# Pairwise rescheduling of the first layer norm in the two-layer graph kernel, with new scratch memory, split input loads and earlier adjacency loads

A Trainium2 kernel in raw Bass, reviewed for correctness before it was run.

## The reference

~~~python
import numpy as np
import jax
import jax.numpy as jnp
def _softmax(x, axis=-1):
    return jax.nn.softmax(x, axis=axis)
def _gelu(x):
    return jax.nn.gelu(x, approximate=True)
def _silu(x):
    return jax.nn.silu(x)
def _sigmoid(x):
    return jax.nn.sigmoid(x)
def _layernorm(x, axis=-1, eps=1e-05):
    m = jnp.mean(x, axis=axis, keepdims=True)
    v = jnp.var(x, axis=axis, keepdims=True)
    return (x - m) / jnp.sqrt(v + eps)
def _scatter_add(tgt, idx, src, axis=0):
    return tgt.at[idx].add(src)
def _segment_sum(src, seg, n):
    return jax.ops.segment_sum(src, seg, n)
kernel_name = 'mk_adj_preln_d2_adj_r2_0a3ae3'
def setup_inputs(seed: int=0):
    np.random.seed(seed)
    _w = jnp.asarray
    def _rec_inputs():
        import jax
        import jax.numpy as jnp
        _gk = jax.random.key(seed)
        x = -9.806e-05 + 1 * jax.random.normal(jax.random.fold_in(_gk, 1), (4096, 64), jnp.float32)
        _a = jax.random.bernoulli(jax.random.fold_in(_gk, 2), 0.000976562, (4096, 4096))
        _a = jnp.logical_or(_a, jnp.swapaxes(_a, -1, -2))
        _a = jnp.logical_or(_a, jnp.eye(4096, dtype=bool))
        adj = _a.astype(jnp.int32)
        return (x, adj)
    x, adj = _rec_inputs()
    def _L0_gnn_setup():
        import jax, jax.numpy as jnp
        import numpy as np
        ALPHA = 0.2
        NEG_BIG = -9000000000000000.0
        key = jax.random.key(seed)
        k1, k2, k3, k4, k5 = jax.random.split(key, 5)
        N, M, F_in, F_out = (4096, 4096, 64, 64)
        item_embs = jax.random.normal(k1, (N, F_in), dtype=jnp.float32)
        entity_embs = jax.random.normal(k2, (M, F_in), dtype=jnp.float32)
        adj = jax.random.randint(k3, (N, M), 0, 2, dtype=jnp.int32)
        W = jax.random.normal(k4, (F_in, F_out), dtype=jnp.float32)
        a = jax.random.normal(k5, (2 * F_out, 1), dtype=jnp.float32)
        return {'item_embs': item_embs, 'entity_embs': entity_embs, 'adj': adj, 'W': W, 'a': a}
    _L0_gnn_all = _L0_gnn_setup()
    _L0_gnn_in = {k: v for k, v in _L0_gnn_all.items() if k in ('entity_embs', 'W', 'a')}
    del _L0_gnn_all
    def _L1_gnn_setup():
        import jax, jax.numpy as jnp
        import numpy as np
        N = 8192
        D = 64
        key = jax.random.key(seed)
        kx, ka = jax.random.split(key)
        x = jax.random.normal(kx, (N, D), dtype=jnp.float32)
        adj = jax.random.randint(ka, (N, N), 0, 2, dtype=jnp.int32)
        return {'x': x, 'adj': adj}
    _L1_gnn_all = _L1_gnn_setup()
    _L1_gnn_in = {k: v for k, v in _L1_gnn_all.items() if k in ()}
    del _L1_gnn_all
    return {'x': x, 'adj': adj, 'L0_gnn_entity_embs': _L0_gnn_in['entity_embs'], 'L0_gnn_W': _L0_gnn_in['W'], 'L0_gnn_a': _L0_gnn_in['a']}
def reference(x, adj, L0_gnn_entity_embs, L0_gnn_W, L0_gnn_a):
    import jax
    import jax.numpy as jnp
    def _L0_gnn_ref(item_embs, entity_embs, adj, W, a):
        import jax, jax.numpy as jnp
        import numpy as np
        ALPHA = 0.2
        NEG_BIG = -9000000000000000.0
        F_out = W.shape[1]
        Wh = item_embs @ W
        We = entity_embs @ W
        a1 = a[:F_out, 0]
        a2 = a[F_out:, 0]
        scores = (Wh @ a1)[:, None] + (We @ a2)[None, :]
        e = jnp.where(scores > 0, scores, ALPHA * scores)
        e = jnp.where(adj > 0, e, NEG_BIG)
        attention = jax.nn.softmax(e, axis=1)
        entity_emb_weighted = attention @ entity_embs
        h_prime = entity_emb_weighted + item_embs
        return jax.nn.elu(h_prime)
    def _L1_gnn_ref(x, adj):
        import jax, jax.numpy as jnp
        import numpy as np
        N = 8192
        D = 64
        a = (adj == 1).astype(x.dtype)
        return jnp.matmul(a, x) + x
    h = jnp.maximum(_layernorm(x, axis=-1), 0.0)
    x = x + _L0_gnn_ref(h, L0_gnn_entity_embs, adj, L0_gnn_W, L0_gnn_a)
    h = jnp.maximum(_layernorm(x, axis=-1), 0.0)
    x = x + _L1_gnn_ref(h, adj)
    return x
_drawn_inputs = setup_inputs
def setup_inputs(seed=0):
    import zlib
    import numpy as np
    out = dict(_drawn_inputs(seed))
    spreads = {}
    factors = {}
    for name, (base, spread) in spreads.items():
        noise = np.random.default_rng([zlib.crc32(name.encode()), seed]).standard_normal(out[name].shape)
        drawn = base * np.exp(spread * noise) if base else spread * noise
        out[name] = jnp.asarray(drawn.astype(out[name].dtype))
    for name, factor in factors.items():
        out[name] = (out[name] * factor).astype(out[name].dtype)
    return out
~~~

## The kernel before

This version passed the check below.

Parts that the change does not touch are left out, as marked.

~~~python
from contextlib import ExitStack
import concourse.bass as bass
from concourse import mybir
P = 128
F32 = mybir.dt.float32
BF16 = mybir.dt.bfloat16
FP8 = mybir.dt.float8e4
I32 = mybir.dt.int32
U16 = mybir.dt.uint16
ALU = mybir.AluOpType
ACT = mybir.ActivationFunctionType
X = mybir.AxisListType.X
ALPHA = 0.2
EPS = 1e-5
HALF = 512
SUB = HALF // P
HALVES = (1, 1, 2, 2, 2)
CHUNK = 2048
RING = 23
YS = 4
KC = 32
STEPS = 18
SHIFT = 13
BASE = 6
ROUND = 1.5 * 2.0 ** 23
FLOOR = 16.0
ORDER = ((0, 0), (0, 1), (1, 0), (1, 1), (2, 0), (2, 1), (3, 0), (3, 1),
# ... lines 28 to 30 left out
PIECE_AT = (78, 82, 87, 91, 96, 100, 105, 109, 114, 118, 122, 126, 130, 134, 138, 142, 146, 150, 154)
PIECES = len(PIECE_AT)
VISITS = (1, 3, 5, 7)
OPENS = (0, 2, 4, 6, 8, 10, 12, 14)
PART_AT = (116, 120, 150)
EDGES = 4
RINGED = 16
def graph_layers(nc, adj_t, xt, ent, w_t, a_cols, eye, out, N, M, D):
    NB = len(HALVES)
    NH = N // HALF
    NP = NH // 2
    NT = M // P
    IT = N // P
    NQ = NT // 4
    first = [sum(HALVES[:b]) for b in range(NB + 1)]
    chunk0 = [f * NQ for f in first]
    NC = chunk0[NB]
    STEPS_ALL = NB * NT
# ... lines 49 to 54 left out
    def step_of(p):
        b = block_of(p)
        return b * NT + (p - chunk0[b]) * tiles(b)
    def step_past(p):
        return step_of(p) + tiles(block_of(p))
    def landed_at(q):
        n = max(0, int((q - 8) * 2.2) - 3) if q < 32 else 0
        return max(n, step_past(q - RING) + 5) if q >= RING else n
    def sum_at(b, k):
        n = landed_at(chunk0[b] + (k + 1) * HALVES[b] - 1) + 1
        return max(n, read_at(b - 1) + 2) if b >= 2 else n
    def read_at(b):
        return sum_at(b, NQ - 1) + 1
    SROWS = [(8,), (14, 18), (13, 15), (13, 15)]
    TURN = [max(read_at(b + 1) - b * NT + d, SROWS[b][-1] + 3) for b, d in ((0, 2), (1, 2), (2, 1), (3, 1))]
    LARGEST = [t + 2 for t in TURN]
    SHIFTS = [t + 3 for t in TURN]
    VROWS = [SHIFTS[0] + 2, SHIFTS[1] + 1, SHIFTS[2] + 1, SHIFTS[3] + 1]
    FIN = [dict(den=1, inv=2, bc=3, t=5, e=6, c=8, xc=9, sq=10, var=11, vs=12, h=15, hi=16, r=18, mid=19, lo=21)]
    FIN += [dict(den=1, inv=2, bc=3, t=4, e=4, c=6, xc=7, sq=7, var=8, vs=9, h=11, hi=11, r=12, mid=12, lo=14)
            ] * (NB - 2)
    LONE_AT = 6
    ctx = ExitStack()
    with ctx:
        def sb(name, shape, dt):
            return ctx.enter_context(nc.sbuf_tensor(name, shape, dt))
        def ps(name, shape, dt=F32):
            return ctx.enter_context(nc.psum_tensor(name, shape, dt))
        def sem(name):
            return ctx.enter_context(nc.semaphore(name))
        am = sb("am", [P, RING, CHUNK], BF16)
        edge = sb("edge", [P, EDGES, 2 * CHUNK], FP8)
        part = sb("part", [P, NP, HALF], F32)
        yp = sb("yp", [P, YS, 2 * HALF], F32)
        s8b = sb("s8b", [P, 2, 2 * HALF], F32)
        vx = sb("vx", [P, 2, 2 * HALF], BF16)
# ... lines 91 to 162 left out
        def gather(v):
            p = ORDER[v][0]
            return pb[:, 3] if v <= VISITS[-1] else (pb[:, 3], pa[:, 0], pa[:, 1], pb[:, 1])[p]
        def bank_s(b, i):
            return (rowp, turned)[i]
        def bank_t(b, i):
            return (turned, rowp)[i]
        ld_w = sem("ld_w")
        ld_eye = sem("ld_eye")
        ld_ent = sem("ld_ent")
        ld_x = sem("ld_x")
        landed = [sem(f"landed{k}") for k in range(RING)]
        edges_in = [sem(f"edges_in{v}") for v in range(len(ORDER))]
        out_done = sem("out_done")
        consts = sem("consts")
        zeroed = sem("zeroed")
        eyeb_ready = sem("eyeb_ready")
        dve_chain = sem("dve_chain")
# ... lines 181 to 245 left out
        def lanes(b):
            return slice(first[b] % 2 * D, first[b] % 2 * D + HALVES[b] * D)
        def pair(b):
            return first[b] // 2
        def natural(b):
            at = slice(first[b] * SUB, first[b + 1] * SUB)
            return rs[:, 0:HALVES[b] * SUB * D].rearrange("p (t d) -> p t d", d=D), at
        OWN = [v for v, (p, j) in enumerate(ORDER) if j // 2 == p]
        def own_at(v):
            return PIECE_AT[v] - 2
        block = ctx.enter_context(nc.Block())
        @block.sync
        def _(sp):
            sp.dma_start(enta[:], ent).then_inc(ld_ent, 16)
            sp.dma_start(mats[:], eye).then_inc(ld_eye, 16)
            sp.dma_start(xs[:], xt).then_inc(ld_x, 16)
            for p in range(NP):
                sp.wait_ge(out_ready, p + 1)
                sp.dma_start(out[p], yp[:, p, 0:HALF]).then_inc(out_done, 16)
            sp.wait_ge(out_done, 16 * NP)
        @block.gpsimd
        def _(pool):
            g = nc.gpsimd
            steps = [0]
            def link(ins):
                steps[0] += 1
                ins.then_inc(pool_chain, 1)
                pool.wait_ge(pool_chain, steps[0])
            def load(q):
                if q == 18:
                    pool.wait_ge(m2_ready, 1)
                if q == 22:
                    pool.wait_ge(wrow_ps, 1)
                if q >= RING:
                    pool.wait_ge(y_made, step_past(q - RING))
                pool.dma_start(am[:, q % RING], adj_t[q]).then_inc(landed[q % RING], 16)
            def load_edges(v):
                p, j = ORDER[v]
                if v >= RINGED:
                    pool.wait_ge(y_made, step_past(ring_chunk(v)))
                elif v >= EDGES:
                    pool.wait_ge(piece_done, v - EDGES + 1)
# ... lines 288 to 296 left out
            g.iota(krow[:], [[1, KC]], base=0, channel_multiplier=0,
                   allow_small_or_imprecise_dtypes=True).then_inc(consts, 1)
            for k in range(P // KC):
                link(g.iota(wk[k * KC:(k + 1) * KC], [[0, 1]], base=1, channel_multiplier=1,
                            allow_small_or_imprecise_dtypes=True))
            g.tensor_scalar(wk[:], wk[:], float(STEPS), 0.0, ALU.mult, ALU.add).then_inc(consts, 1)
            g.memset(onesf[:], 1.0).then_inc(consts, 1)
            g.memset(onesb[:], 1.0).then_inc(consts, 1)
            g.memset(unit[:], 1.0).then_inc(consts, 1)
# ... lines 306 to 310 left out
            for q in range(4):
                load(q)
            pool.wait_ge(w1_sb, 1)
            g.tensor_tensor(w8[:], onesf[:], w1c[:].to_broadcast([P, P]), ALU.mult).then_inc(w8_ready, 1)
            pool.wait_ge(ld_eye, 16)
            link(g.tensor_tensor(w8s[:], w1c[:].to_broadcast([P, 2]), mean2, ALU.mult))
            g.tensor_scalar(w8s[:], w8s[:], float(D), 0.0, ALU.mult, ALU.add).then_inc(w8_ready, 1)
            def spread_out(p):
                pool.wait_ge(var0_sb, p + 1)
                link(g.tensor_scalar(rstd0[:, p], rstd0[:, p], 1.0, EPS, ALU.mult, ALU.add))
                link(g.tensor_tensor(rstd0[:, p], rstd0[:, p], mhalf[:], ALU.pow))
                g.tensor_tensor(yp[:, p].rearrange("p (t k) -> p t k", k=P),
                                eyef.unsqueeze(1).to_broadcast([P, 2 * SUB, P]),
                                rstd0[:, p].unsqueeze(2).to_broadcast([P, 2 * SUB, P]), ALU.mult).then_inc(sd_ready, 1)
            for q in range(4, 8):
                load(q)
            for p in range(NP):
                spread_out(p)
                for q in range(8 + 2 * p, 10 + 2 * p):
                    load(q)
            pool.wait_ge(esum_sb, 1)
            def third(k, dst):
                return g.tensor_tensor(dst, esp[:, 0], eyef[:, k:k + 1].to_broadcast([P, D + 1]), ALU.mult)
            w = 2 * (D + 1)
            link(g.tensor_tensor(ta[:, 0:w], ta[:, 0:w], ta[:, w:2 * w], ALU.add))
            link(g.tensor_tensor(esum[:, 0], ta[:, 0:D + 1], ta[:, D + 1:w], ALU.add))
# ... lines 337 to 350 left out
            def own(w):
                p, j = ORDER[w]
                at = j % 2 * HALF
                pool.wait_ge(eyeb_ready, 1)
                pool.wait_ge(edges_in[w], 32 if p == 0 else 16)
                for i in range(SUB):
                    e = edges(w)[:, i, at + i * P:at + (i + 1) * P]
                    g.tensor_tensor(e, e, eyeb[:], ALU.add, saturate=False).then_inc(own_ready, 1)
            def edges_at(v):
                if v >= RINGED:
                    return max(116 + 3 * (v - RINGED), step_past(ring_chunk(v)))
                return PIECE_AT[v - EDGES] + 5 if v >= EDGES else PIECE_AT[v] - 16
            q, v = 16, 0
            for n in range(STEPS_ALL):
                b, jt = n // NT, n % NT
                while q < NC and (q < RING or step_past(q - RING) <= n):
                    load(q)
                    q += 1
                while v < len(ORDER) and edges_at(v) <= n:
                    load_edges(v)
                    v += 1
                if b >= 1 and jt == FIN[b - 1]["vs"] + 1:
                    deviations(b - 1)
                for w in OWN:
                    if w < PIECES and n == own_at(w):
                        own(w)
            for w in range(v, len(ORDER)):
# ... lines 378 to 380 left out
            deviations(NB - 1)
            for w in OWN[6:]:
                own(w)
        @block.scalar
        def _(act):
            sc = nc.scalar
            act.dma_start(wt_sb[:], w_t).then_inc(ld_w, 16)
            act.dma_start(a_sb[:], a_cols).then_inc(ld_w, 16)
            act.wait_ge(wrow_ps, 1)
            sc.copy(wrow[:], turned[:, 0:D]).then_inc(wrow_sb, 1)
            sc.activation(w1c[:], turned[:, D:D + 1], ACT.Copy, scale=1 - ALPHA).then_inc(w1_sb, 1)
            act.wait_ge(ld_eye, 16)
            sc.copy(eyeb[:], eyef).then_inc(eyeb_ready, 1)
            def s_rows(b, h):
                i = h - first[b]
                act.wait_ge(srow_ps, h + 1)
                if b >= 2 and i == 0:
                    act.wait_ge(y_made, (b - 1) * NT)
                sc.copy(s8b[:, b % 2, i * HALF:(i + 1) * HALF], bank_s(b, i)).then_inc(s8_ready, 1)
            def v_rows(b, h):
                i = h - first[b]
                act.wait_ge(vrow_ps, h + 1)
                if b >= 2 and i == 0:
                    act.wait_ge(am_ready, chunk0[b - 1])
                    act.wait_ge(lone_ready, b - 1)
                sc.copy(vx[:, b % 2, i * HALF:(i + 1) * HALF], bank_s(b, i)).then_inc(vx_ready, 1)
            def sums_out(b):
                act.wait_ge(pv_done, (b + 1) * NT)
                if b >= 1:
                    act.wait_ge(inv_ps, b)
                    act.wait_ge(a_ready, b)
                else:
                    act.wait_ge(zeroed, 1)
                if HALVES[b] == 2:
                    act.wait_ge(h_ready, b)
                    sc.copy(inv, dens[D:P, :]).then_inc(den_sb, 1)
                    sc.copy(rs[D:P], dens[0:D, :]).then_inc(den_sb, 1)
                    sc.copy(num[:], acc2(b)).then_inc(num_sb, 2)
                    return
                for h in range(first[b], first[b + 1]):
                    s = h % 2
                    sc.copy(rows[D + s * 32:D + s * 32 + 1], acc(h)[D:D + 1, :]).then_inc(den_sb, 1)
                for h in range(first[b], first[b + 1]):
                    s = h % 2
                    sc.copy(num[s * D:(s + 1) * D], acc(h)[0:D, :]).then_inc(num_sb, 1)
            def negatives(b):
                act.wait_ge(a_ready, b + 1)
                sc.activation(tm[:], ta[:], ACT.Relu, scale=-1.0).then_inc(neg_ready, 1)
                act.wait_ge(neg_ready, b + 1)
                sc.activation(tm[:], tm[:], ACT.Exp, scale=-1.0).then_inc(expm_ready, 1)
            def squares(b):
                act.wait_ge(xc_ps, b + 1)
                sc.activation(tm[:], turned, ACT.Square).then_inc(sq_ready, 1)
                sc.activation(ta[:], turned, ACT.Relu).then_inc(relu_ready, 1)
            def variances(b):
                act.wait_ge(var_ps, b + 1)
                if b >= 1:
                    act.wait_ge(hh_ready, b)
                sc.copy(rstd[:], rowp[:, 0:2 * SUB]).then_inc(var_sb, 1)
            def highs(b):
                hh, at = natural(b)
                act.wait_ge(hh_ready, b + 1)
                sc.copy(h3[:, at, 0:D], hh).then_inc(hi_ready, 1)
            def middles(b):
                hh, at = natural(b)
                act.wait_ge(rest_ready, b + 1)
                sc.copy(h3[:, at, D:2 * D], hh).then_inc(mid_ready, 1)
            def move_out(k):
                act.wait_ge(piece_done, VISITS[k] + 1)
                sc.copy(part[:, k], pb[:, 3]).then_inc(part_ready, 1)
            for p in range(NP):
                act.wait_ge(x0_ps, p + 1)
                sc.activation(yp[:, p, 0:HALF], pb[:, p], ACT.Square).then_inc(x0_sq, 1)
                sc.activation(h0[:, p], pb[:, p], ACT.Relu).then_inc(x0_relu, 1)
                act.wait_ge(var0_ps, p + 1)
                sc.copy(rstd0[:, p].rearrange("p (s c) -> p c s", s=2),
                        rowp[:, p * 2 * SUB:(p + 1) * 2 * SUB].rearrange("p (c s) -> p c s", s=2)
                        ).then_inc(var0_sb, 1)
            def s_cols(pairs, src):
                sc.copy(s8c[:, pairs.start * 2 * SUB:pairs.stop * 2 * SUB].rearrange("p (u s c) -> p u c s", s=2, c=SUB),
                        src.rearrange("p (u c s) -> p u c s", c=SUB, s=2)).then_inc(s_col, 1)
            act.wait_ge(esum_ps, 1)
            sc.copy(ta[:, 0:4 * (D + 1)], pa[:, 1, 0:4 * (D + 1)]).then_inc(esum_sb, 1)
            s_rows(0, 0)
            act.wait_ge(s8c_ps, 1)
            s_cols(slice(0, 1), pb[:, 0, 0:2 * SUB])
            v_rows(0, 0)
            act.wait_ge(tb_ready, 1)
            for n in range(STEPS_ALL):
                b, jt = n // NT, n % NT
                act.wait_ge(y_made, n + 1)
                y = yp[:, n % YS, 0:width(b)]
                sc.activation(y, y, ACT.Exp, bias=tbias[:, jt:jt + 1]).then_inc(exp_done, 1)
                if n == 3:
                    act.wait_ge(s8c_ps, 2)
                    s_cols(slice(1, NP), pb[:, 3, 0:(NP - 1) * 2 * SUB])
                if b >= 1:
                    f = FIN[b - 1]
                    if jt == f["den"]:
                        sums_out(b - 1)
                    if jt == f["e"]:
                        negatives(b - 1)
# ... lines 483 to 506 left out
        def _(dve):
# ... lines 508 to 510 left out
                steps[0] += 1
                ins.then_inc(dve_chain, 1)
                dve.wait_ge(dve_chain, steps[0])
            def normed(p):
                dve.wait_ge(rstd0_ps, p + 1)
                dve.wait_ge(x0_relu, p + 1)
                v.tensor_tensor(h0[:, p], h0[:, p], pb[:, p], ALU.mult).then_inc(h0_ready, 1)
            dve.wait_ge(ld_w, 32)
            v.tensor_copy(arep, a_sb[:, 1:2].to_broadcast([D, P])).then_inc(arep_ready, 1)
            dve.wait_ge(wrow_sb, 1)
            dve.wait_ge(ld_ent, 16)
            link(v.tensor_tensor(prod, enta[:, :, 0:D], wrow[:].unsqueeze(1).to_broadcast([P, NT, D]), ALU.mult))
            link(v.tensor_reduce(tcol[:], prod, X, ALU.add))
            v.tensor_reduce(m2[:, 0:1], tcol[:], X, ALU.max)
            link(v.tensor_reduce(m2[:, 2:3], tcol[:], X, ALU.min))
            v.tensor_scalar(m2[:, 1:2], m2[:, 2:3], -1.0, None, ALU.mult).then_inc(m2_ready, 1)
            v.tensor_scalar(t8neg[:], tcol[:], ALPHA - 1.0, None, ALU.mult)
            dve.wait_ge(m2t_ps, 1)
            link(v.tensor_reduce(r2[:], turned[0:2, 2 * P:3 * P], X, ALU.max))
            v.tensor_scalar(d2[:], eyef[0:2, 0:2], r2[:], None, ALU.mult).then_inc(d2_ready, 1)
            dve.wait_ge(lim_ps, 1)
            link(v.tensor_copy(lim[:, 0:2], turned[:, 3 * P:3 * P + 2]))
# ... lines 533 to 547 left out
            v.tensor_tensor(gtab[:], gtab[:], pw[:].bitcast(F32).unsqueeze(2).to_broadcast([P, NT, KC]),
                            ALU.mult).then_inc(gtab_ready, 1)
            link(v.tensor_scalar(lim[:, 5:6], lim[:, 2:3], 1.0 / ((KC - 1.0) * STEPS), None, ALU.mult))
            link(v.tensor_scalar(lim[:, 6:7], lim[:, 5:6], -1.5 * STEPS + 0.5 - BASE / SHIFT + 0.05, None, ALU.mult))
# ... lines 552 to 555 left out
            def read_sums(b):
                W = width(b)
                sums = pa[:, 0:HALVES[b]].rearrange("p k i -> p (k i)").bitcast(I32)
                dve.wait_ge(g_done, (b + 1) * NQ)
                if b >= 1:
                    dve.wait_ge(gt_ps, first[b])
                link(v.tensor_scalar(gmax[:, 0:W], sums, wk[:], None, ALU.min))
                v.scalar_tensor_tensor(out=gmax[:, 0:W], in0=sums, scalar=2.0 ** -23 / SHIFT, in1=gmax[:, 0:W],
                                       op0=ALU.mult, op1=ALU.add).then_inc(gmax_ready, 1)
            def largest(b, h):
                i = h - first[b]
                dve.wait_ge(gt_ps, h + 1)
                v.tensor_reduce(um[:, i * SUB:(i + 1) * SUB], bank_t(b, i).rearrange("p (c k) -> p c k", k=P),
                                X, ALU.max).then_inc(um_ready, 1)
            def shifts(b):
                s = HALVES[b] * SUB
                dve.wait_ge(um_ready, first[b + 1])
                dve.wait_ge(s_col, 1 if b <= 1 else 2)
                v.tensor_scalar(vq[:, 3, 0:s], um[:, 0:s], STEPS / 2.0, -3e38, ALU.is_ge, ALU.mult)
                link(v.tensor_scalar(vq[:, 0, 0:s], um[:, 0:s], lim[:, 5:6], lim[:, 7:8], ALU.mult, ALU.add))
                link(v.tensor_tensor(vq[:, 1, 0:s], vq[:, 0, 0:s], s8c[:, first[b] * SUB:first[b + 1] * SUB], ALU.add))
                link(v.scalar_tensor_tensor(out=vq[:, 2, 0:s], in0=vq[:, 0, 0:s], scalar=ALPHA, in1=vq[:, 1, 0:s],
                                            op0=ALU.mult, op1=ALU.max))
                link(v.tensor_scalar(vb[:, 0, 0:s], vq[:, 2, 0:s], -1.0, lim[:, 9:10], ALU.mult, ALU.subtract))
                link(v.scalar_tensor_tensor(out=vb[:, 1, 0:s], in0=vq[:, 3, 0:s], scalar=-8.0, in1=vb[:, 0, 0:s],
                                            op0=ALU.add, op1=ALU.max))
# ... lines 582 to 585 left out
                v.tensor_tensor(vd[:, 0:s], eyeb[:].unsqueeze(1).to_broadcast([P, s, P]),
                                vb[:, 2, 0:s].unsqueeze(2).to_broadcast([P, s, P]), ALU.mult).then_inc(vd_ready, 1)
            def put_shift(b, c):
                q = chunk0[b] + c
# ... lines 590 to 609 left out
            def weighted(b):
# ... lines 611 to 614 left out
                link(v.tensor_tensor(ta[:], num[:], turned, ALU.mult))
                v.tensor_tensor(ta[:], ta[:], h0[:, pair(b)], ALU.add).then_inc(a_ready, 1)
            def rows_on(b):
                p, r = pair(b), lanes(b)
                dve.wait_ge(expm_ready, b + 1)
                link(v.scalar_tensor_tensor(out=ta[:], in0=ta[:], scalar=0.0, in1=tm[:], op0=ALU.max, op1=ALU.add))
                v.tensor_tensor(xs[r, p], ta[r], xs[r, p], ALU.add).then_inc(c_ready, 1)
            def normed_again(b):
                m = HALVES[b]
# ... lines 624 to 627 left out
                v.tensor_tensor(hh.rearrange("p (s c) d -> p c s d", s=m),
                                turned.rearrange("p (c s d) -> p c s d", c=SUB, d=D)[:, :, s:s + m],
                                rstd[:].rearrange("p (c s) -> p c s", s=2)[:, :, s:s + m].unsqueeze(3).to_broadcast(
                                    [P, SUB, m, D]), ALU.mult).then_inc(hh_ready, 1)
            def rests(b):
                hh, at = natural(b)
                dve.wait_ge(hi_ready, b + 1)
                v.tensor_tensor(hh, hh, h3[:, at, 0:D], ALU.subtract).then_inc(rest_ready, 1)
            def lasts(b):
                hh, at = natural(b)
                dve.wait_ge(mid_ready, b + 1)
                v.tensor_tensor(h3[:, at, 2 * D:3 * D], hh, h3[:, at, D:2 * D], ALU.subtract).then_inc(h_ready, 1)
            def add_part(k):
                p = ORDER[VISITS[k]][0]
                dve.wait_ge(part_ready, k + 1)
                dve.wait_ge(xc_ps, unit_of(2 * p + 1))
                return v.tensor_tensor(xs[:, p], xs[:, p], part[:, k], ALU.add)
            normed(0)
            normed(1)
            normed(2)
            dve.wait_ge(eyeb_ready, 1)
            read_sums(0)
            largest(0, 0)
            shifts(0)
            normed(3)
            put_shift(0, 0)
            lone_rows(0)
            for n in range(STEPS_ALL):
                b, jt = n // NT, n % NT
                W = width(b)
                T = tiles(b)
# ... lines 659 to 663 left out
                if n >= YS:
                    dve.wait_ge(pv_done, n - YS + 1)
                v.scalar_tensor_tensor(out=yp[:, n % YS, 0:W], in0=s8b[:, b % 2, 0:W], scalar=t8neg[:, jt:jt + 1],
                                       in1=am[:, (chunk0[b] + c) % RING, jt % T * W:(jt % T + 1) * W],
                                       op0=ALU.max, op1=ALU.add).then_inc(y_made, 1)
                if jt % T == T // 2 - 1 and c + 1 < HALVES[b] * NQ:
                    put_shift(b, c + 1)
                if b >= 1:
                    f = FIN[b - 1]
                    if jt == f["inv"]:
                        inverses(b - 1)
                    if jt == f["t"]:
                        weighted(b - 1)
                    if jt == f["c"]:
# ... lines 678 to 704 left out
            link(add_part(len(PART_AT)))
            for p in range(NP):
                dve.wait_ge(piece_done, 26 + 2 * p)
                v.scalar_tensor_tensor(out=yp[:, p, 0:HALF], in0=gather(24 + 2 * p), scalar=-1.0, in1=xs[:, p],
                                       op0=ALU.add, op1=ALU.add).then_inc(out_ready, 1)
        @block.tensor
        def _(pe):
            t = nc.tensor
            pe.wait_ge(arep_ready, 1)
            t.matmul(turned[:, 0:D], arep, wt_sb[:, 0:D], start=True, stop=True)
            t.matmul(turned[:, D:D + 1], wt_sb[:], a_sb[:, 0:1], start=True, stop=True).then_inc(wrow_ps, 1)
            def variance(p):
                pe.wait_ge(x0_sq, p + 1)
                if p >= 1:
                    pe.wait_ge(var0_sb, p)
                for c in range(SUB):
                    at = (p * SUB + c) * 2
                    mm = t.matmul(rowp[:, at:at + 2], yp[:, p, c * P:(c + 1) * P], mean2, start=True, stop=True)
                mm.then_inc(var0_ps, 1)
            def deviation(p):
                pe.wait_ge(sd_ready, p + 1)
                pe.wait_ge(x0_relu, p + 1)
                for s in range(2):
                    mm = t.matmul(pb[s * D:(s + 1) * D, p], onesf[:, 0:D], yp[:, p, s * HALF:(s + 1) * HALF],
                                  start=True, stop=True, tile_position=(0, s * D))
                mm.then_inc(rstd0_ps, 1)
            def s_rows(b, h):
                i = h - first[b]
                pe.wait_ge(h0_ready, h // 2 + 1)
                pe.wait_ge(w8_ready, 2)
                if b == 0:
                    pe.wait_ge(var0_sb, NP)
                if b >= 1:
                    pe.wait_ge(vx_ready, first[b])
                    pe.wait_ge(s8_ready, first[b])
                if b >= 2:
                    if i == 0:
                        pe.wait_ge(var_sb, b - 1)
                    else:
                        pe.wait_ge(hh_ready, b - 1)
                s = h % 2 * D
                t.matmul(bank_s(b, i), w8[s:s + D], h0[s:s + D, h // 2], start=True, stop=True).then_inc(srow_ps, 1)
            def s_cols(pairs, dst):
                for k, p in enumerate(pairs):
                    for c in range(SUB):
                        at = (k * SUB + c) * 2
                        mm = t.matmul(dst[:, at:at + 2], h0[:, p, c * P:(c + 1) * P], w8s[:], start=True, stop=True)
                mm.then_inc(s8c_ps, 1)
            def biggest(b, k):
                m, T, W = HALVES[b], tiles(b), width(b)
                for q in range(chunk0[b] + k * m, chunk0[b] + (k + 1) * m):
                    pe.wait_ge(landed[q % RING], 16 * (q // RING + 1))
                if b >= 1 and k == 0:
                    pe.wait_ge(gmax_ready, b)
                if b == 2 and k == 0:
                    pe.wait_ge(esum_sb, 1)
                for i in range(m):
                    for g in range(4):
                        jt = 4 * k + g
                        at = jt % T * W + i * HALF
                        mm = t.matmul(pa[g * KC:(g + 1) * KC, i], gtab[:, jt],
                                      am[:, (chunk0[b] + jt // T) % RING, at:at + HALF],
                                      start=(k == 0), stop=(k == NQ - 1), tile_position=(0, g * KC))
                mm.then_inc(g_done, 1)
            def turn(b, h):
                i = h - first[b]
# ... lines 771 to 774 left out
                for c in range(SUB):
                    mm = t.transpose(bank_t(b, i)[:, c * P:(c + 1) * P],
                                     gmax[:, i * HALF + c * P:i * HALF + (c + 1) * P], eyef)
                mm.then_inc(gt_ps, 1)
            def v_rows(b, h):
                i = h - first[b]
                pe.wait_ge(vd_ready, b + 1)
                pe.wait_ge(um_ready, first[b + 1])
                t.matmul(bank_s(b, i), onesb[:], vd[:, i * SUB:(i + 1) * SUB].rearrange("p c k -> p (c k)"),
                         start=True, stop=True).then_inc(vrow_ps, 1)
            def lone_rows(b, h):
                i = h - first[b]
# ... lines 787 to 796 left out
            def spread(b):
# ... lines 798 to 800 left out
                else:
                    pe.wait_ge(hh_ready, b)
                t.matmul(turned, pick[D:P], inv, start=True, stop=True).then_inc(inv_ps, 1)
            def centred(b):
                pe.wait_ge(c_ready, b + 1)
                t.matmul(turned, centre, xs[:, pair(b)], start=True, stop=True).then_inc(xc_ps, 1)
            def variance_again(b):
                pe.wait_ge(sq_ready, b + 1)
                pe.wait_ge(relu_ready, b + 1)
                for c in range(SUB):
                    mm = t.matmul(rowp[:, 2 * c:2 * c + 2], tm[:, c * P:(c + 1) * P], mean2, start=True, stop=True)
                mm.then_inc(var_ps, 1)
                for c in range(SUB):
                    mm = t.transpose(turned[:, c * P:(c + 1) * P], ta[:, c * P:(c + 1) * P], eyef)
                mm.then_inc(hn_ps, 1)
            def neighbours(v, i):
                p, j = ORDER[v]
                jt = j * SUB + i
                if i == 0:
                    pe.wait_ge(edges_in[v], 32 if p == 0 else 16)
                    pe.wait_ge(h_ready, unit_of(j))
                    if v in OWN:
                        pe.wait_ge(own_ready, (OWN.index(v) + 1) * SUB)
                    if v == 0:
                        pe.wait_ge(s_col, 2)
                    elif v - 1 in VISITS:
                        pe.wait_ge(part_ready, VISITS.index(v - 1) + 1)
                    if v == 10:
                        pe.wait_ge(gmax_ready, NB)
                    if v == 14:
                        pe.wait_ge(num_sb, first[NB - 2] + 2)
                for k in range(3):
                    for s in range(2):
                        mm = t.matmul(gather(v)[s * D:(s + 1) * D, :], h3[:, jt, k * D:(k + 1) * D],
                                      edges(v)[:, i, s * HALF:(s + 1) * HALF],
                                      start=(v in OPENS and i == 0 and k == 0),
                                      stop=((v in VISITS or j == NH - 1) and i == SUB - 1 and k == 2),
                                      tile_position=(0, s * D))
                if i == SUB - 1:
                    mm.then_inc(piece_done, 1)
            pe.wait_ge(ld_eye, 16)
            pe.wait_ge(ld_x, 16)
            for p in range(NP):
                t.matmul(pb[:, p], centre, xs[:, p], start=True, stop=True).then_inc(x0_ps, 1)
            variance(0)
            pe.wait_ge(wrow_sb, 1)
            pe.wait_ge(w1_sb, 1)
            pe.wait_ge(m2_ready, 1)
            t.transpose(turned[0:2, 2 * P:3 * P], m2[:, 0:2], eyef).then_inc(m2t_ps, 1)
            pe.wait_ge(d2_ready, 1)
            pe.wait_ge(consts, 6)
            t.matmul(turned[:, 3 * P:3 * P + 2], onesf[0:2, :], d2[:], start=True, stop=True).then_inc(lim_ps, 1)
            for p in range(1, NP):
                variance(p)
            pe.wait_ge(ld_ent, 16)
            w = 4 * (D + 1)
            for k in range(NT // 4):
                mm = t.matmul(pa[:, 1, 0:w], onesf[:], enta[:, 4 * k:4 * k + 4].rearrange("p t d -> p (t d)"),
                              start=(k == 0), stop=(k == NT // 4 - 1))
            mm.then_inc(esum_ps, 1)
            deviation(0)
            pe.wait_ge(gtab_ready, 1)
            for k in range(3):
                biggest(0, k)
            deviation(1)
            s_rows(0, 0)
            pe.wait_ge(h0_ready, 1)
            s_cols((0,), pb[:, 0])
            biggest(0, 3)
            biggest(0, 4)
            deviation(2)
            biggest(0, 5)
            biggest(0, 6)
            deviation(3)
            biggest(0, 7)
            turn(0, 0)
            v_rows(0, 0)
            pe.wait_ge(h0_ready, NP)
            s_cols(range(1, NP), pb[:, 3])
            for n in range(STEPS_ALL):
                b, jt = n // NT, n % NT
                for b2 in range(1, NB):
                    for k in range(NQ):
                        if sum_at(b2, k) == n:
                            biggest(b2, k)
                if b >= 1:
                    f = FIN[b - 1]
                    if jt == f["bc"]:
                        spread(b - 1)
                    if jt == f["xc"]:
                        centred(b - 1)
                    if jt == f["var"]:
                        variance_again(b - 1)
                if b + 1 < NB:
                    for i, h in enumerate(range(first[b + 1], first[b + 2])):
                        if jt == SROWS[b][i]:
                            s_rows(b + 1, h)
                        if jt == TURN[b]:
                            turn(b + 1, h)
                        if jt == VROWS[b]:
                            v_rows(b + 1, h)
                pe.wait_ge(exp_done, n + 1)
                if HALVES[b] == 1:
                    t.matmul(acc(first[b])[0:D + 1, :], enta[:, jt], yp[:, n % YS, 0:HALF],
                             start=(jt == 0), stop=(jt == NT - 1)).then_inc(pv_done, 1)
                else:
                    if jt == 0 and b >= 3:
                        pe.wait_ge(num_sb, first[b - 1] if b >= 4 else first[2])
                    for s in range(2):
                        t.matmul(acc2(b)[s * D:(s + 1) * D, :], enta[:, jt, 0:D], yp[:, n % YS, s * HALF:(s + 1) * HALF],
# ... lines 911 to 914 left out
                if HALVES[b] == 2 and jt % 2 == 1:
# ... lines 916 to 918 left out
                    for r in range(2):
                        for s in range(2):
                            at = r * D + s * 32
                            mm = t.matmul(dens[at:at + 32, :], onesf[:, 0:32],
                                          yp[:, (n - 1 + r) % YS, s * HALF:(s + 1) * HALF],
                                          start=(jt == 1), stop=(jt == NT - 1), tile_position=(0, at))
                    mm.then_inc(pv_done, 2)
                if jt == LONE_AT:
                    for h in range(first[b], first[b + 1]):
# ... lines 928 to 938 left out
def kernel(x, adj, L0_gnn_entity_embs, L0_gnn_W, L0_gnn_a):
# ... lines 940 to 942 left out
    N, D = x.shape
    M = adj.shape[1]
    NT, NP = M // P, N // HALF // 2
# ... lines 946 to 969 left out
    ins = {k: nc.dram_tensor(k, v.shape, mybir.dt.from_np(v.dtype), kind="ExternalInput").ap()
           for k, v in arrays.items()}
    out = nc.dram_tensor("out", (NP, P, HALF), F32, kind="ExternalOutput").ap()
# ... lines 973 to 977 left out
~~~

## The change

The start-up path normalises all four row pairs before the attention steps begin, though only pair 0 is needed at once. This version prepares pair 0 up front and spreads pairs 1 to 3 over steps listed in `NORM_AT`. One PSUM bank, `pb[:, 3]`, and the still unused `part` buffer serve as scratch. The weight loads move to the sync queue ahead of the larger ones, `x` is loaded in two pieces, and the adjacency ring is filled without pauses between normalisations.

~~~diff
--- before.py
+++ after.py
@@ -73,8 +73,9 @@
     FIN = [dict(den=1, inv=2, bc=3, t=5, e=6, c=8, xc=9, sq=10, var=11, vs=12, h=15, hi=16, r=18, mid=19, lo=21)]
     FIN += [dict(den=1, inv=2, bc=3, t=4, e=4, c=6, xc=7, sq=7, var=8, vs=9, h=11, hi=11, r=12, mid=12, lo=14)
             ] * (NB - 2)
     LONE_AT = 6
+    NORM_AT = {1: 3, 2: 34, 3: 50}
     ctx = ExitStack()
     with ctx:
         def sb(name, shape, dt):
             return ctx.enter_context(nc.sbuf_tensor(name, shape, dt))
@@ -170,8 +171,9 @@
         ld_w = sem("ld_w")
         ld_eye = sem("ld_eye")
         ld_ent = sem("ld_ent")
         ld_x = sem("ld_x")
+        ld_xs = sem("ld_xs")
         landed = [sem(f"landed{k}") for k in range(RING)]
         edges_in = [sem(f"edges_in{v}") for v in range(len(ORDER))]
         out_done = sem("out_done")
         consts = sem("consts")
@@ -255,11 +257,14 @@
             return PIECE_AT[v] - 2
         block = ctx.enter_context(nc.Block())
         @block.sync
         def _(sp):
+            sp.dma_start(wt_sb[:], w_t).then_inc(ld_w, 16)
+            sp.dma_start(a_sb[:], a_cols).then_inc(ld_w, 16)
             sp.dma_start(enta[:], ent).then_inc(ld_ent, 16)
             sp.dma_start(mats[:], eye).then_inc(ld_eye, 16)
-            sp.dma_start(xs[:], xt).then_inc(ld_x, 16)
+            sp.dma_start(xs[:, 0], xt[:, 0]).then_inc(ld_x, 16)
+            sp.dma_start(xs[:, 1:NP], xt[:, 1:NP]).then_inc(ld_xs, 16)
             for p in range(NP):
                 sp.wait_ge(out_ready, p + 1)
                 sp.dma_start(out[p], yp[:, p, 0:HALF]).then_inc(out_done, 16)
             sp.wait_ge(out_done, 16 * NP)
@@ -318,17 +323,16 @@
             def spread_out(p):
                 pool.wait_ge(var0_sb, p + 1)
                 link(g.tensor_scalar(rstd0[:, p], rstd0[:, p], 1.0, EPS, ALU.mult, ALU.add))
                 link(g.tensor_tensor(rstd0[:, p], rstd0[:, p], mhalf[:], ALU.pow))
-                g.tensor_tensor(yp[:, p].rearrange("p (t k) -> p t k", k=P),
+                g.tensor_tensor(part[:, 0:2].rearrange("p h (t k) -> p (h t) k", k=P),
                                 eyef.unsqueeze(1).to_broadcast([P, 2 * SUB, P]),
                                 rstd0[:, p].unsqueeze(2).to_broadcast([P, 2 * SUB, P]), ALU.mult).then_inc(sd_ready, 1)
             for q in range(4, 8):
                 load(q)
-            for p in range(NP):
-                spread_out(p)
-                for q in range(8 + 2 * p, 10 + 2 * p):
-                    load(q)
+            spread_out(0)
+            for q in range(8, RING):
+                load(q)
             pool.wait_ge(esum_sb, 1)
             def third(k, dst):
                 return g.tensor_tensor(dst, esp[:, 0], eyef[:, k:k + 1].to_broadcast([P, D + 1]), ALU.mult)
             w = 2 * (D + 1)
@@ -359,14 +363,17 @@
             def edges_at(v):
                 if v >= RINGED:
                     return max(116 + 3 * (v - RINGED), step_past(ring_chunk(v)))
                 return PIECE_AT[v - EDGES] + 5 if v >= EDGES else PIECE_AT[v] - 16
-            q, v = 16, 0
+            q, v = RING, 0
             for n in range(STEPS_ALL):
                 b, jt = n // NT, n % NT
-                while q < NC and (q < RING or step_past(q - RING) <= n):
+                while q < NC and step_past(q - RING) <= n:
                     load(q)
                     q += 1
+                for p, at in NORM_AT.items():
+                    if n == at + 3:
+                        spread_out(p)
                 while v < len(ORDER) and edges_at(v) <= n:
                     load_edges(v)
                     v += 1
                 if b >= 1 and jt == FIN[b - 1]["vs"] + 1:
@@ -383,10 +390,8 @@
                 own(w)
         @block.scalar
         def _(act):
             sc = nc.scalar
-            act.dma_start(wt_sb[:], w_t).then_inc(ld_w, 16)
-            act.dma_start(a_sb[:], a_cols).then_inc(ld_w, 16)
             act.wait_ge(wrow_ps, 1)
             sc.copy(wrow[:], turned[:, 0:D]).then_inc(wrow_sb, 1)
             sc.activation(w1c[:], turned[:, D:D + 1], ACT.Copy, scale=1 - ALPHA).then_inc(w1_sb, 1)
             act.wait_ge(ld_eye, 16)
@@ -447,34 +452,40 @@
                 sc.copy(h3[:, at, D:2 * D], hh).then_inc(mid_ready, 1)
             def move_out(k):
                 act.wait_ge(piece_done, VISITS[k] + 1)
                 sc.copy(part[:, k], pb[:, 3]).then_inc(part_ready, 1)
-            for p in range(NP):
+            def norm_squares(p):
                 act.wait_ge(x0_ps, p + 1)
-                sc.activation(yp[:, p, 0:HALF], pb[:, p], ACT.Square).then_inc(x0_sq, 1)
-                sc.activation(h0[:, p], pb[:, p], ACT.Relu).then_inc(x0_relu, 1)
+                sc.activation(part[:, 2], pb[:, 3], ACT.Square).then_inc(x0_sq, 1)
+                sc.activation(h0[:, p], pb[:, 3], ACT.Relu).then_inc(x0_relu, 1)
+            def norm_variances(p):
                 act.wait_ge(var0_ps, p + 1)
                 sc.copy(rstd0[:, p].rearrange("p (s c) -> p c s", s=2),
-                        rowp[:, p * 2 * SUB:(p + 1) * 2 * SUB].rearrange("p (c s) -> p c s", s=2)
-                        ).then_inc(var0_sb, 1)
-            def s_cols(pairs, src):
-                sc.copy(s8c[:, pairs.start * 2 * SUB:pairs.stop * 2 * SUB].rearrange("p (u s c) -> p u c s", s=2, c=SUB),
-                        src.rearrange("p (u c s) -> p u c s", c=SUB, s=2)).then_inc(s_col, 1)
+                        pb[:, 3, 0:2 * SUB].rearrange("p (c s) -> p c s", s=2)).then_inc(var0_sb, 1)
+            def s_cols(p):
+                act.wait_ge(s8c_ps, p + 1)
+                sc.copy(s8c[:, p * 2 * SUB:(p + 1) * 2 * SUB].rearrange("p (s c) -> p c s", s=2),
+                        pb[:, 3, 0:2 * SUB].rearrange("p (c s) -> p c s", s=2)).then_inc(s_col, 1)
+            norm_squares(0)
+            norm_variances(0)
             act.wait_ge(esum_ps, 1)
             sc.copy(ta[:, 0:4 * (D + 1)], pa[:, 1, 0:4 * (D + 1)]).then_inc(esum_sb, 1)
             s_rows(0, 0)
-            act.wait_ge(s8c_ps, 1)
-            s_cols(slice(0, 1), pb[:, 0, 0:2 * SUB])
+            s_cols(0)
             v_rows(0, 0)
             act.wait_ge(tb_ready, 1)
             for n in range(STEPS_ALL):
                 b, jt = n // NT, n % NT
                 act.wait_ge(y_made, n + 1)
                 y = yp[:, n % YS, 0:width(b)]
                 sc.activation(y, y, ACT.Exp, bias=tbias[:, jt:jt + 1]).then_inc(exp_done, 1)
-                if n == 3:
-                    act.wait_ge(s8c_ps, 2)
-                    s_cols(slice(1, NP), pb[:, 3, 0:(NP - 1) * 2 * SUB])
+                for p, at in NORM_AT.items():
+                    if n == at:
+                        norm_squares(p)
+                    if n == at + 2:
+                        norm_variances(p)
+                    if n == at + 14:
+                        s_cols(p)
                 if b >= 1:
                     f = FIN[b - 1]
                     if jt == f["den"]:
                         sums_out(b - 1)
@@ -513,9 +524,9 @@
                 dve.wait_ge(dve_chain, steps[0])
             def normed(p):
                 dve.wait_ge(rstd0_ps, p + 1)
                 dve.wait_ge(x0_relu, p + 1)
-                v.tensor_tensor(h0[:, p], h0[:, p], pb[:, p], ALU.mult).then_inc(h0_ready, 1)
+                v.tensor_tensor(h0[:, p], h0[:, p], pb[:, 3], ALU.mult).then_inc(h0_ready, 1)
             dve.wait_ge(ld_w, 32)
             v.tensor_copy(arep, a_sb[:, 1:2].to_broadcast([D, P])).then_inc(arep_ready, 1)
             dve.wait_ge(wrow_sb, 1)
             dve.wait_ge(ld_ent, 16)
@@ -569,9 +580,9 @@
                                 X, ALU.max).then_inc(um_ready, 1)
             def shifts(b):
                 s = HALVES[b] * SUB
                 dve.wait_ge(um_ready, first[b + 1])
-                dve.wait_ge(s_col, 1 if b <= 1 else 2)
+                dve.wait_ge(s_col, pair(b) + 1)
                 v.tensor_scalar(vq[:, 3, 0:s], um[:, 0:s], STEPS / 2.0, -3e38, ALU.is_ge, ALU.mult)
                 link(v.tensor_scalar(vq[:, 0, 0:s], um[:, 0:s], lim[:, 5:6], lim[:, 7:8], ALU.mult, ALU.add))
                 link(v.tensor_tensor(vq[:, 1, 0:s], vq[:, 0, 0:s], s8c[:, first[b] * SUB:first[b + 1] * SUB], ALU.add))
                 link(v.scalar_tensor_tensor(out=vq[:, 2, 0:s], in0=vq[:, 0, 0:s], scalar=ALPHA, in1=vq[:, 1, 0:s],
@@ -642,15 +653,12 @@
                 dve.wait_ge(part_ready, k + 1)
                 dve.wait_ge(xc_ps, unit_of(2 * p + 1))
                 return v.tensor_tensor(xs[:, p], xs[:, p], part[:, k], ALU.add)
             normed(0)
-            normed(1)
-            normed(2)
             dve.wait_ge(eyeb_ready, 1)
             read_sums(0)
             largest(0, 0)
             shifts(0)
-            normed(3)
             put_shift(0, 0)
             lone_rows(0)
             for n in range(STEPS_ALL):
                 b, jt = n // NT, n % NT
@@ -667,8 +675,11 @@
                                        in1=am[:, (chunk0[b] + c) % RING, jt % T * W:(jt % T + 1) * W],
                                        op0=ALU.max, op1=ALU.add).then_inc(y_made, 1)
                 if jt % T == T // 2 - 1 and c + 1 < HALVES[b] * NQ:
                     put_shift(b, c + 1)
+                for p, at in NORM_AT.items():
+                    if n == at + 12:
+                        normed(p)
                 if b >= 1:
                     f = FIN[b - 1]
                     if jt == f["inv"]:
                         inverses(b - 1)
@@ -712,29 +723,29 @@
             t = nc.tensor
             pe.wait_ge(arep_ready, 1)
             t.matmul(turned[:, 0:D], arep, wt_sb[:, 0:D], start=True, stop=True)
             t.matmul(turned[:, D:D + 1], wt_sb[:], a_sb[:, 0:1], start=True, stop=True).then_inc(wrow_ps, 1)
+            def first_centred(p):
+                if p >= 1:
+                    pe.wait_ge(s_col, p)
+                pe.wait_ge(ld_x if p == 0 else ld_xs, 16)
+                t.matmul(pb[:, 3], centre, xs[:, p], start=True, stop=True).then_inc(x0_ps, 1)
             def variance(p):
                 pe.wait_ge(x0_sq, p + 1)
-                if p >= 1:
-                    pe.wait_ge(var0_sb, p)
+                pe.wait_ge(x0_relu, p + 1)
                 for c in range(SUB):
-                    at = (p * SUB + c) * 2
-                    mm = t.matmul(rowp[:, at:at + 2], yp[:, p, c * P:(c + 1) * P], mean2, start=True, stop=True)
+                    mm = t.matmul(pb[:, 3, 2 * c:2 * c + 2], part[:, 2, c * P:(c + 1) * P], mean2, start=True, stop=True)
                 mm.then_inc(var0_ps, 1)
             def deviation(p):
                 pe.wait_ge(sd_ready, p + 1)
-                pe.wait_ge(x0_relu, p + 1)
                 for s in range(2):
-                    mm = t.matmul(pb[s * D:(s + 1) * D, p], onesf[:, 0:D], yp[:, p, s * HALF:(s + 1) * HALF],
-                                  start=True, stop=True, tile_position=(0, s * D))
+                    mm = t.matmul(pb[s * D:(s + 1) * D, 3], onesf[:, 0:D], part[:, s], start=True, stop=True,
+                                  tile_position=(0, s * D))
                 mm.then_inc(rstd0_ps, 1)
             def s_rows(b, h):
                 i = h - first[b]
                 pe.wait_ge(h0_ready, h // 2 + 1)
                 pe.wait_ge(w8_ready, 2)
-                if b == 0:
-                    pe.wait_ge(var0_sb, NP)
                 if b >= 1:
                     pe.wait_ge(vx_ready, first[b])
                     pe.wait_ge(s8_ready, first[b])
                 if b >= 2:
@@ -743,13 +754,12 @@
                     else:
                         pe.wait_ge(hh_ready, b - 1)
                 s = h % 2 * D
                 t.matmul(bank_s(b, i), w8[s:s + D], h0[s:s + D, h // 2], start=True, stop=True).then_inc(srow_ps, 1)
-            def s_cols(pairs, dst):
-                for k, p in enumerate(pairs):
-                    for c in range(SUB):
-                        at = (k * SUB + c) * 2
-                        mm = t.matmul(dst[:, at:at + 2], h0[:, p, c * P:(c + 1) * P], w8s[:], start=True, stop=True)
+            def s_cols(p):
+                pe.wait_ge(h0_ready, p + 1)
+                for c in range(SUB):
+                    mm = t.matmul(pb[:, 3, 2 * c:2 * c + 2], h0[:, p, c * P:(c + 1) * P], w8s[:], start=True, stop=True)
                 mm.then_inc(s8c_ps, 1)
             def biggest(b, k):
                 m, T, W = HALVES[b], tiles(b), width(b)
                 for q in range(chunk0[b] + k * m, chunk0[b] + (k + 1) * m):
@@ -821,9 +831,9 @@
                     pe.wait_ge(h_ready, unit_of(j))
                     if v in OWN:
                         pe.wait_ge(own_ready, (OWN.index(v) + 1) * SUB)
                     if v == 0:
-                        pe.wait_ge(s_col, 2)
+                        pe.wait_ge(s_col, NP)
                     elif v - 1 in VISITS:
                         pe.wait_ge(part_ready, VISITS.index(v - 1) + 1)
                     if v == 10:
                         pe.wait_ge(gmax_ready, NB)
@@ -838,46 +848,33 @@
                                       tile_position=(0, s * D))
                 if i == SUB - 1:
                     mm.then_inc(piece_done, 1)
             pe.wait_ge(ld_eye, 16)
-            pe.wait_ge(ld_x, 16)
-            for p in range(NP):
-                t.matmul(pb[:, p], centre, xs[:, p], start=True, stop=True).then_inc(x0_ps, 1)
-            variance(0)
+            first_centred(0)
             pe.wait_ge(wrow_sb, 1)
             pe.wait_ge(w1_sb, 1)
             pe.wait_ge(m2_ready, 1)
             t.transpose(turned[0:2, 2 * P:3 * P], m2[:, 0:2], eyef).then_inc(m2t_ps, 1)
+            variance(0)
             pe.wait_ge(d2_ready, 1)
             pe.wait_ge(consts, 6)
             t.matmul(turned[:, 3 * P:3 * P + 2], onesf[0:2, :], d2[:], start=True, stop=True).then_inc(lim_ps, 1)
-            for p in range(1, NP):
-                variance(p)
             pe.wait_ge(ld_ent, 16)
             w = 4 * (D + 1)
             for k in range(NT // 4):
                 mm = t.matmul(pa[:, 1, 0:w], onesf[:], enta[:, 4 * k:4 * k + 4].rearrange("p t d -> p (t d)"),
                               start=(k == 0), stop=(k == NT // 4 - 1))
             mm.then_inc(esum_ps, 1)
             deviation(0)
             pe.wait_ge(gtab_ready, 1)
-            for k in range(3):
+            for k in range(4):
                 biggest(0, k)
-            deviation(1)
             s_rows(0, 0)
-            pe.wait_ge(h0_ready, 1)
-            s_cols((0,), pb[:, 0])
-            biggest(0, 3)
-            biggest(0, 4)
-            deviation(2)
-            biggest(0, 5)
-            biggest(0, 6)
-            deviation(3)
-            biggest(0, 7)
+            s_cols(0)
+            for k in range(4, NQ):
+                biggest(0, k)
             turn(0, 0)
             v_rows(0, 0)
-            pe.wait_ge(h0_ready, NP)
-            s_cols(range(1, NP), pb[:, 3])
             for n in range(STEPS_ALL):
                 b, jt = n // NT, n % NT
                 for b2 in range(1, NB):
                     for k in range(NQ):
@@ -890,8 +887,17 @@
                     if jt == f["xc"]:
                         centred(b - 1)
                     if jt == f["var"]:
                         variance_again(b - 1)
+                for p, at in NORM_AT.items():
+                    if n == at:
+                        first_centred(p)
+                    if n == at + 2:
+                        variance(p)
+                    if n == at + 8:
+                        deviation(p)
+                    if n == at + 14:
+                        s_cols(p)
                 if b + 1 < NB:
                     for i, h in enumerate(range(first[b + 1], first[b + 2])):
                         if jt == SROWS[b][i]:
                             s_rows(b + 1, h)
~~~

## The check

The check is the build for the chip, then a run in the instruction-level simulator with its race detector on. The run must end, and the outputs must be finite and agree with the reference within bounds. The ways it can end:

A. it passes
B. a data race: two accesses to the same memory (SBUF, PSUM or DRAM) that nothing orders, a PSUM bank conflict among them
C. a semaphore race: a wait that different increments can meet, or an increment or clear that is not ordered with a wait and can change what the wait sees
D. deadlock or hang: instructions wait on each other for ever, whether the build finds the cycle, the simulator stops, or the run times out
E. NaN or inf turns up in an output or on the way
F. wrong values: finite, but they differ from the reference by more than the check allows
G. a read of memory that was never written or still holds another tile's data, or an access out of bounds
H. the build refuses the kernel: no space, an operand or instruction that the hardware rules do not allow, or a check of the builder such as low-precision accumulation
I. the chip stops the program with an error

## The review, before the run

The sizes are N = M = 4096, NP = 4, NT = 32 and NQ = 8. Blocks begin at steps 0, 32, 64, 96 and 128. `pair(b)` is 0, 0, 1, 2, 3.

**PSUM bank `pb[:, 3]`.** Six accesses per pair now share it.
- `first_centred(p)` writes it, and ACT reads it twice.
- `variance(p)` overwrites it after waiting on both `x0_sq` and `x0_relu`.
- ACT copies eight columns out (`var0_sb`). Pool waits on that before `sd_ready`, and `deviation(p)` waits on `sd_ready`.
- DVE's `normed(p)` waits on `rstd0_ps`, and `s_cols(p)` on PE waits on `h0_ready`.
- ACT copies the columns (`s_col`), and the next pair waits with `pe.wait_ge(s_col, p)`.

Each handover carries a semaphore, so there is no bank conflict and no early overwrite. The first gather into this bank is piece 0, near step 78. It waits on `s_col` reaching NP, which ACT completes at step 50 + 14 = 64. All matmuls here are single start/stop groups, so stale written-bits do not matter.

The accumulators are defined in hidden lines. The shown waits fit banks of `pb` other than `pb[:, 3]` for them and for `dens`. The old code also kept `pb[:, 3]` for column sums during the first steps.

**Scratch in `part`.**
- ACT's next square into `part[:, 2]` follows its own wait on `var0_ps` for the previous pair.
- Pool's next write of `part[:, 0:2]` follows `var0_sb`, whose chain passes through the previous `deviation`, `normed` and `s_col`.
- `move_out` writes `part` only after `piece_done`, later in PE order than `deviation(3)` at step 58.
- The view `p h (t k) -> p (h t) k` merges strides 512 and 128 with four tiles, so it is regular. `part[:, s]` holds the same four tiles as the old half of `yp`.

**Deadlock, step by step.** For pair 1 (at = 3):
- Step 3: PE centres before waiting for exp 3, and ACT squares after exp 3.
- Step 5: PE and ACT do the variance.
- Pool's trip 6 spreads, having waited only for `y_made` 4.
- Step 11: PE deviation. Step 15: DVE. Step 17: PE, then ACT.

Every wait points to an earlier step, or to the top of the same PE step. Pair 2 uses steps 34, 36, 37, 42, 46 and 48. Pair 3 uses 50, 52, 53, 58, 62 and 64, and its `s_col` 3 arrives at 48.

Pool blocked in trip 37 or 53 does not starve PE. A ring load issued at `step_past(q - RING)` is consumed at least six steps later. Pool's `deviations(0)` at trip 45 needs ACT step 44 only.

**Consumers.**
- `s_rows(2, 2)` at step 46 needs `h0_ready` 2 (DVE step 15).
- `s_rows(3, 4)` at 77 needs 3 (step 46).
- `s_rows(4, 6)` at 109 needs 4 (step 62).
- `shifts(b)` waits `pair(b) + 1`, which covers exactly its own columns of `s8c`. The wait for b = 2 falls at step 56, and `s_col` 2 comes at 17.

**Start-up.** ACT's `norm_variances(0)` waits for PE's variance, which follows `m2_ready`. DVE produces that from `wrow_sb` and `ld_ent` alone. Pool's waits in `load(18)` and `load(22)` therefore cannot close a cycle. Dropping the `var0_sb` wait in `s_rows` is sound, because the variances no longer use `rowp`.

**Loads.** `ld_w` still counts two DMAs and is awaited at 32. `xs[:, 0]` and `xs[:, 1:NP]` have separate semaphores, and later DVE writes to `xs` follow PE's reads through the chain. `xt` must be three-dimensional, which the old whole-tensor copy into `xs[:]` suggests.

**Numerics.** The products, fp32 types and column orders `(c s)` to `(s c)` are unchanged.

**Least trust.** Chunks 16 to 22 are now loaded before the `esum_sb` wait, and `part` is used from the start. A hidden alias in either would race. The waits on `m2_ready` and `wrow_ps` in `load` fit `prod` and `arep` living in ring slots, and both precede the overwrites.

Chances: A 86%, B 5%, C 1%, D 3%, E 1%, F 1%, G 1%, H 2%, I 0%.

Forecast: A

## The result

The version passed the check. It also gave the right result on a Trainium2 chip.

## Why

No earlier try and no run with a part left out is printed. The pass and the right chip result decide the outcome; the reasons below come from the code. The trips use N = M = 4096, so NP = 4, NT = 32 and NQ = 8.

**One PSUM bank for all normalisation work.** `pb[:, 3]` changes hands several times per pair.
- `first_centred(p)` fills it, and ACT's Square and Relu both read it.
- `variance(p)` overwrites the same bank, and waits for both reads: `pe.wait_ge(x0_sq, p + 1)` and `pe.wait_ge(x0_relu, p + 1)`.
- In the old code the variances went to `rowp`, and the `x0_relu` wait stood in `deviation`. Left there, it would have let PE write the bank while the Relu still read it. The Trainium skill's PSUM page calls such overlap of two engines on one bank and quadrant a collision.
- `deviation(p)` overwrites the variance columns. Pool signals `sd_ready` only after `var0_sb`, so ACT's copy is finished.
- `s_cols(p)` overwrites the deviations after `pe.wait_ge(h0_ready, p + 1)`, which DVE's `normed(p)` raises.
- The next pair waits with `pe.wait_ge(s_col, p)`.

**Spacing of the pairs.** `NORM_AT` is `{1: 3, 2: 34, 3: 50}`, and a pair ends 14 steps after it begins: at 17, 48 and 64. Had pair 3 begun at 47, `first_centred(3)` would stand in PE's code at step 47 and `s_cols(2)` at step 48. The first waits for `s_col` 3. ACT raises that only after the second, so PE would wait for its own later instruction. That variant was not run.

**Readiness before use.** DVE normalises at steps 15, 46 and 62.
- `s_rows` in PE for blocks 2, 3 and 4 first runs at steps 46, 77 and 109 and needs `h0_ready` 2, 3 and 4.
- `shifts(b)` waits for `pair(b) + 1`, that is 1, 1, 2, 3 and 4, matching one increment per pair. Its wait for block 2 falls at step 56, and `s_col` 2 comes at step 17.
- The gather starts near step 78 behind `pe.wait_ge(s_col, NP)`. Keeping the old count of 2 there would have removed the direct wait for the last two pairs. Whether the surrounding step waits would still order them is not shown.

**Scratch in `part`.** The next square into `part[:, 2]` follows ACT's own wait on `var0_ps` for the previous pair. Pool's next write of `part[:, 0:2]` follows `var0_sb`. That count is reached only after PE has passed the previous `s_cols` and so the previous `deviation`. `move_out` follows `piece_done`, which PE raises well after `deviation(3)` at step 58. Since the first layer norm no longer uses `yp` as scratch, the score steps cannot collide with it there.

**Start-up.** Pool runs `spread_out(0)` and then loads chunks 8 to 22. It waits in `load(18)` for `m2_ready` and in `load(22)` for `wrow_ps`. Neither depends on Pool's later work. `ld_w` is still raised by two loads and awaited at 32, the full sum, so moving both to the sync queue changes no count. `xs[:, 0]` and the rest of `xs` have separate semaphores, and `first_centred` picks the right one.

**Not settled.** Some lines between the printed ones are left out, among them any views that share memory with the ring and the placement of some PSUM accumulators. That no hidden line makes an unordered access to `pb[:, 3]`, `part` or the ring slots now filled earlier rests on the pass, not on a printed line. Any gain in time is not shown.

## On a chip

The check's race detector looks for PSUM bank conflicts that nothing orders; the Trainium skill's PSUM page says that on a chip a collision brings an error status and mostly wrong data. Here a chip run gave the right result, but no timing is shown.

## The review in hindsight

The forecast was right. The deciding step was following `pb[:, 3]` from engine to engine and finding that "Each handover carries a semaphore", together with the trip count ending in "Every wait points to an earlier step, or to the top of the same PE step." The numbers for the consumers also hold: 56 for the `shifts(2)` wait and 46, 77 and 109 for `s_rows`.

One count is wrong. "Six accesses per pair now share it" should be nine: the centred write, the Square and Relu reads, the variance write, its copy, the deviation write, the read in `normed`, the column-sum write and its copy. The list beneath that sentence covers all nine, so the conclusion is unharmed.

The place named as deserving least trust, a possible hidden alias of ring slots 16 to 22 or of `part`, could not be closed from the printed lines. The pass closed it.

## What to carry to other kernels

When several temporaries are folded into one PSUM bank, list every write and read in turn and find the wait for each handover, because a wait that was enough with separate banks may now stand one instruction too late. When a batched phase becomes one phase per item, recount every threshold on its semaphores and check that one item ends before the next begins in each engine's code order. Then check that each item ends before the first consumer that waits for it in the same in-order stream.
